# A change to a kernel

A Trainium2 kernel in raw Bass. Each change is traced through the code before it is run; then its result is given, and at the end why.

## The inputs

From the reference program:

~~~python
kernel_name = 'mk_audio_tower_d1_tok_audfeat512_r4_a30714'
~~~

The reference program's inputs, by name, type and shape:

~~~text
x: float32 [64, 375, 128]
L0_tok_W: float32 [128, 2048]
L0_tok_b: float32 [128]
L0_attn_w_qkv: float32 [128, 384]
L0_attn_w_out: float32 [128, 128]
L0_attn_b_out: float32 [128]
L0_ffn_w1: float32 [64, 128, 256]
L0_ffn_b1: float32 [64, 256]
L0_ffn_w2: float32 [64, 256, 128]
L0_ffn_b2: float32 [64, 128]
L0_ffn_router_w: float32 [128, 64]
L0_ffn_router_b: float32 [64]
~~~

## The kernel

This version passes the check below. Parts that the changes do not touch are left out, as marked.

~~~python
from contextlib import ExitStack
import concourse.bass as bass
from concourse import mybir
ALU = mybir.AluOpType
ACT = mybir.ActivationFunctionType
F32 = mybir.dt.float32
F32R = mybir.dt.float32r
AX_X = mybir.AxisListType.X
P = 128
EPS = 1e-5
PATCH, STRIDE = 16, 8
HEADS = 8
TOPK = 42
TAKEN = -2.0
def audio_tower(nc, x, tok_W, tok_b, w_qkv, w_out, b_out, w1, b1, w2, b2, router_w, router_b, out):
    B, T, D = x.shape
    E, _, H = w1.shape
    N = out.shape[1]
    M = N + 1
    HD = D // HEADS
    SCALE = float(HD) ** -0.5
    PAIRS = B // 2
    PN, PM = 2 * N, 2 * M
    TOK = B * N
    GP = 4
    GROUPS = PAIRS // GP
    GN = GP * PN
    TILES = TOK // P
    assert D == P and TOK % P == 0 and H == 2 * P and E * 2 == P and PATCH == 2 * STRIDE
    BLK = 512
    blocks = [(s, min(BLK, TOK - s)) for s in range(0, TOK, BLK)]
    NB = len(blocks)
    NG = NB // 2
    chunks = [(blocks[2 * c][0], blocks[2 * c][1] + blocks[2 * c + 1][1]) for c in range(NG)]
    HALVES = 2 * E
# ... lines 36 to 39 left out
    with ExitStack() as ctx:
        def sb(name, shape, dt=F32):
            return ctx.enter_context(nc.sbuf_tensor(name, shape, dt))
        def sem(name):
            return ctx.enter_context(nc.semaphore(name))
        ps = ctx.enter_context(nc.psum_tensor("ps", [P, 8, BLK], F32))
        ident = sb("ident", [P, P])
        ones_mean = sb("ones_mean", [P, P])
        ones_row = sb("ones_row", [1, P])
        eps_col = sb("eps_col", [P, 1])
        head_mask = sb("head_mask", [P, HEADS])
        parity_mask = sb("parity_mask", [PN, 2, HD])
# ... lines 52 to 55 left out
        rw_sb = sb("rw_sb", [P, E])
        rb_sb = sb("rb_sb", [1, E])
        b1_raw = sb("b1_raw", [P, P])
        b1T = sb("b1T", [P, HALVES])
        b2_sb = sb("b2_sb", [E, D])
        b1_col = sb("b1_col", [P, 4, 1])
        zeros2 = sb("zeros2", [P, 4])
        pool_tick = sb("pool_tick", [P, 1])
        hT = sb("hT", [P, TOK])
        xn = sb("xn", [P, TOK])[:, :]
        gbuf = sb("gbuf", [P, 2, TOK])
# ... lines 67 to 70 left out
        g_hi = parts_hi[:, 0:2 * TOK].rearrange("p (s n) -> p s n", s=2)
        g_lo = parts_lo[:, 0:2 * TOK].rearrange("p (s n) -> p s n", s=2)
        x_hi = sb("x_hi", [P, TOK], F32R)
        x_lo = sb("x_lo", [P, TOK], F32R)
        w_raw = sb("w_raw", [P, 2, 2 * H])
        w_hi = sb("w_hi", [P, 2, 2 * H], F32R)
        w_lo = sb("w_lo", [P, 2, 2 * H], F32R)
        gflat = gbuf[:, :, :].rearrange("p a b -> p (a b)")
        cflat = cbuf[:, :, :].rearrange("p a b -> p (a b)")
        xin = gflat[:, 0:GP * STRIDE * D].rearrange("p (a b) -> p a b", a=GP)
# ... lines 81 to 86 left out
        xc = cflat[:, LN0:LN0 + 2 * GN].rearrange("p (s n) -> p s n", s=2)
        sq = cflat[:, LN0 + 2 * GN:LN0 + 4 * GN].rearrange("p (s n) -> p s n", s=2)
        at = [0]
        def carve(cols):
            at[0] += cols
            return cflat[:, at[0] - cols:at[0]]
        q_st = carve(2 * 128).rearrange("p (s b n) -> p s b n", s=2, b=2)
        x_st = carve(2 * 4 * N).rearrange("p (s b c n) -> p s b c n", s=2, b=2, c=2)
        k_blk = carve(4 * HEADS * N).rearrange("p (s b h n) -> p s b h n", s=2, b=2, h=HEADS)
        v_blk = carve(8 * D).rearrange("p (s b d) -> p s b d", s=4, b=2)
        prob = carve(2 * HEADS * N).rearrange("p (s h n) -> p s h n", s=2, h=HEADS)
# ... lines 98 to 117 stand in the diff
        s_wraw = sem("s_wraw")
        s_wt = sem("s_wt")
        s_wt_hi = sem("s_wt_hi")
        s_wt_lo = sem("s_wt_lo")
        s_xzero = sem("s_xzero")
        s_xin = [sem(f"s_xin{p}") for p in range(GP)]
        s_xt = sem("s_xt")
        s_xt_hi = sem("s_xt_hi")
        s_xt_lo = sem("s_xt_lo")
# ... lines 127 to 139 stand in the diff
        w_hi_done = sem("w_hi_done")
        up_done = sem("up_done")
        gelu_done = sem("gelu_done")
        mul_done = sem("mul_done")
# ... lines 144 to 150 stand in the diff
        s_out = sem("s_out")
# ... lines 152 to 166 stand in the diff
        def _(sp):
# ... lines 168 to 177 stand in the diff
                frames(0, p)
            small = [(bias_cols[:, 0:1], tok_b.rearrange("(p a) -> p a", a=1)),
                     (bias_cols[:, 1:2], b_out.rearrange("(p a) -> p a", a=1)),
                     (wqkv_sb[:, :], w_qkv), (wout_sb[:, :], w_out), (rw_sb[:, :], router_w),
                     (rb_sb[:, :], router_b.rearrange("(a e) -> a e", a=1)),
                     (b1_raw[:, :], b1.rearrange("e (j h) -> (e j) h", j=2)), (b2_sb[:, :], b2)]
            for dst, src in small:
                sp.dma_start(dst, src).then_inc(s_small, 16)
            with sp.Fori(1, GROUPS) as g:
                for p in range(GP):
                    sp.wait_ge(s_xt, (g - 1) * XT_STEPS + 2 * p + 2)
                    frames(g, p)
            def weights(e, slot):
                sp.dma_start(w_raw[:, slot, 0:H], w1[bass.ds(e, 1), :, :].rearrange("a d h -> d (a h)")).then_inc(w_loaded[slot], 16)
                sp.dma_start(w_raw[:, slot, H:2 * H].rearrange("p (j d) -> p j d", j=2),
                             w2[bass.ds(e, 1), :, :].rearrange("a (j p) d -> p (a j) d", j=2)).then_inc(w_loaded[slot], 16)
            def combine(e, slot):
                sp.dma_start(cbuf[:, slot, :], comb_dram[bass.ds(e, 1), :].to_broadcast([P, TOK])).then_inc(c_loaded[slot], 16)
            for e in range(2):
                weights(e, e)
            sp.wait_ge(r_s["t"], TILES)
            sp.wait_ge(r_s["ct"], NB)
            sp.dma_start(comb_dram, combT).then_inc(r_s["dram"], 16)
            sp.wait_ge(r_s["dram"], 16)
            for e in range(2):
                combine(e, e)
            with sp.Fori(0, EX2) as i:
                for slot in range(2):
                    sp.wait_ge(w_split, 2 * i + slot + 1)
# ... lines 207 to 217 stand in the diff
            pool.memset(pool_tick[:, :], 0.0).then_inc(s_tick, 1)
            pool.memset(ident[:, :], 0.0).then_inc(s_const, 1)
            pool.memset(ones_mean[:, :], 1.0 / D).then_inc(s_const, 1)
            pool.memset(ones_row[:, :], 1.0).then_inc(s_const, 1)
            pool.memset(eps_col[:, :], EPS).then_inc(s_const, 1)
            pool.memset(head_mask[:, :], 1.0).then_inc(s_const, 1)
            pool.memset(parity_mask[:, :, :], 1.0).then_inc(s_const, 1)
            pool.memset(zeros2[:, :], 0.0).then_inc(s_const, 1)
# ... lines 226 to 228 left out
            pool.affine_select(out=head_mask[:, :], in_=head_mask[:, :], compare_op=ALU.is_ge, fill=0.0, base=0,
                               pattern=[[-HD, HEADS]], channel_multiplier=1).then_inc(s_const, 1)
            pool.affine_select(out=parity_mask[:, 0, :], in_=parity_mask[:, 0, :], compare_op=ALU.is_ge, fill=0.0,
                               base=N - 1, pattern=[[0, HD]], channel_multiplier=-1).then_inc(s_const, 1)
            pool.affine_select(out=parity_mask[:, 1, :], in_=parity_mask[:, 1, :], compare_op=ALU.is_ge, fill=0.0,
                               base=-N, pattern=[[0, HD]], channel_multiplier=1).then_inc(s_const, 1)
            pool.wait_ge(s_const, 11)
            pool.affine_select(out=head_mask[:, :], in_=head_mask[:, :], compare_op=ALU.is_ge, fill=0.0, base=HD - 1,
                               pattern=[[HD, HEADS]], channel_multiplier=-1).then_inc(s_const, 1)
            pool.wait_ge(ln[0]["xn"], GROUPS)
            pool.memset(q_st[:, :, :, :], 0.0).then_inc(at_s["zero"], 1)
            def stage(i, s):
                if s is not None:
                    src = xn[:, bass.ds(i * PN, PN)].rearrange("p (n b) -> p b n", b=2)
                    for c in range(2):
                        pool.tensor_copy(x_st[:, s, :, c, :], src).then_inc(at_s["xst"], 1)
            for s in range(2):
                stage(s, s)
            with pool.Fori(0, PAIRS // 2 - 1) as j:
# ... lines 248 to 253 stand in the diff
                if not first:
                    pool.wait_ge(s_tick, e - 1)
                    pool.wait_ge(down_done, (e - 1) * 2 * NG)
                    pool.tensor_tensor(pool_tick[:, :], eps_col[:, :], eps_col[:, :], ALU.add).then_inc(s_tick, 1)
                pool.tensor_copy(w_hi[:, slot, :], w_raw[:, slot, :]).then_inc(w_hi_done, 1)
                pool.wait_ge(w_hi_done, e + 1)
                pool.tensor_tensor(w_lo[:, slot, :], w_raw[:, slot, :], w_hi[:, slot, :].bitcast(F32),
                                   ALU.subtract).then_inc(w_split, 1)
# ... lines 262 to 267 left out
        def _(pe):
            pe.wait_ge(s_const, 12)
            pe.wait_ge(s_wraw, 16)
            Wv = W_raw[:, :].rearrange("e (d f) -> e f d", f=PATCH)
            for f in range(PATCH):
                mm = pe.transpose(ps[:, 4 + f // 4, f % 4 * P:(f % 4 + 1) * P], Wv[:, f, :], ident[:, :])
                if f % 4 == 3:
                    mm.then_inc(s_wt, 1)
# ... lines 276 to 282 stand in the diff
                    r = 4 * half + c
                    mm = pe.transpose(ps[:, k % 4, c * PM:(c + 1) * PM], xin[0:PM, p, r * D:(r + 1) * D],
                                      ident[0:PM, 0:PM])
                mm.then_inc(s_xt, 1)
            def embed(g, f, slot):
                r, s = f % STRIDE, f // STRIDE
                hi = xT_hi[:, slot, r, :, 2 * s:2 * s + PN]
# ... lines 290 to 293 left out
                mm = pe.matmul(o, WT_hi[:, f, :], hi, start=False, stop=(f == PATCH - 1))
# ... lines 295 to 317 left out
            pe.wait_ge(s_wt_lo, 4)
            tokens(0, 0, first=True)
            with pe.Fori(0, GROUPS // 2 - 1) as j:
                tokens(2 * j + 1, 1)
                tokens(2 * j + 2, 0)
# ... lines 323 to 359 stand in the diff
                for b in range(2):
                    mm = pe.matmul(ps[0:PN, s, 2 * PN + b * D:2 * PN + (b + 1) * D], x_st[:, s, b, :, :],
                                   wqkv_sb[:, 2 * D:3 * D], start=True, stop=True)
                mm.then_inc(at_s["qk"], 1)
            def scores(i, s, first):
                pe.wait_ge(at_s["k"], i + 1)
                if not first:
                    pe.wait_ge(at_s["sub"], i - 1)
                for b in range(2):
                    mm = pe.matmul(ps[64 * b:64 * b + 64, 2 + s, 0:HEADS * N], q_st[:, s, b, :], k_blk[:, s, b, :, :],
# ... lines 370 to 376 stand in the diff
                    mm = pe.transpose(ps[0:PN, 4, c * P:(c + 1) * P], prob[:, s, 2 * c:2 * c + 2, :], ident[:, :])
                mm.then_inc(at_s["t"], 1)
            def weigh(i, s, vs, first):
                pe.wait_ge(at_s["pt"], i + 1)
                if not first:
# ... lines 382 to 390 stand in the diff
                if not first:
                    pe.wait_ge(at_s["res"], i)
                pe.matmul(ps[:, 6, 0:PN], wout_sb[:, :], o_st[:, s, :], start=True, stop=True).then_inc(at_s["pr"], 1)
            def attend(i, q, t=None):
                if runs(t, 0):
                    project_in(i, q % 2, t in (0, 1))
                if runs(t, 4):
                    project_out(i - 4, q % 2, t == 4)
                if runs(t, 1):
                    scores(i - 1, (q - 1) % 2, t in (1, 2))
                if runs(t, 3):
# ... lines 402 to 427 stand in the diff
                if free:
                    pe.wait_ge(gelu_done, k0 + t - 1)
                cols = slice(j * P, (j + 1) * P)
                o = ps[:, 6 + t % 2, 0:n]
# ... lines 432 to 438 stand in the diff
                    pe.wait_ge(lo_done, m0 + t // 2 + 1)
                cols = slice(H + j * P, H + (j + 1) * P)
# ... lines 441 to 448 stand in the diff
                    if t == 0 and q % 2 == 0:
                        pe.wait_ge(w_split, (n + 2) // 2 if isinstance(n, int) else n[1])
                    nn = n if isinstance(n, int) else n[0]
                    up(nn * NB, t, (q // 2, q % 2), True)
# ... lines 453 to 478 stand in the diff
                act.wait_ge(s_wt, c + 1)
                act.activation(WT_hi[:, 4 * c:4 * c + 4, :], ps[:, 4 + c, :].rearrange("p (f e) -> p f e", f=4),
                               ACT.Copy).then_inc(s_wt_hi, 1)
            def frames_hi(g, k, slot):
                act.wait_ge(s_xt, g * XT_STEPS + k + 1)
                p, half = k // 2, k % 2
                act.activation(xT_hi[:, slot, 4 * half:4 * half + 4, p, :],
                               ps[:, k % 4, 0:4 * PM].rearrange("p (r m) -> p r m", r=4), ACT.Copy).then_inc(s_xt_hi, 1)
            def tokens_out(g, slot):
                act.wait_ge(s_tok, g + 1)
                act.activation(hT[:, bass.ds(g * GN, GN)], ps[:, 4 + slot, 0:GN], ACT.Identity,
                               bias=bias_cols[:, 0:1]).then_inc(s_tok_out, 1)
# ... lines 491 to 509 left out
            tokens(0, 0, first=True)
            with act.Fori(0, GROUPS // 2 - 1) as j:
                tokens(2 * j + 1, 1)
                tokens(2 * j + 2, 0)
            tokens(GROUPS - 1, 1, last=True)
# ... lines 515 to 549 stand in the diff
                                   ACT.Copy).then_inc(at_s["pt"], 1)
                if runs(t, 1):
# ... lines 552 to 572 stand in the diff
                act.activation(gbuf[:, gs, s:s + m], ps[:, 6 + t % 2, 0:m], ACT.Gelu,
                               bias=b1_col[:, b, :]).then_inc(gelu_done, 1)
            def high(m, c, gs, free):
                s, n = chunks[c]
                act.wait_ge(mul_done, m + 1)
                if free:
                    act.wait_ge(down_done, m + 1 - 2 * NG)
                act.activation(g_hi[:, gs, s:s + n], gbuf[:, gs, s:s + n], ACT.Copy).then_inc(hi_done, 1)
            def step(n, gs, first, early, q=None):
                b = n if q is None else q
                if b % 2 == 0:
                    act.wait_ge(b1_ready, n // 2 + 1 if q is None else 2 * i + q // 2 + 1)
                for c in range(NG):
                    if not early:
                        act.wait_ge(lo_done, (n - 2) * NG + c + 1)
                    gelu(n, 2 * c, gs, b)
                    gelu(n, 2 * c + 1, gs, b)
                    if c == 0:
                        if not first:
# ... lines 592 to 598 stand in the diff
            with act.Fori(1, HALVES // 4) as i:
# ... lines 600 to 612 stand in the diff
            for c in range(4):
                dve.wait_ge(s_wt_hi, c + 1)
                dve.tensor_tensor(WT_lo[:, 4 * c:4 * c + 4, :], ps[:, 4 + c, :].rearrange("p (f e) -> p f e", f=4),
                                  WT_hi[:, 4 * c:4 * c + 4, :].bitcast(F32), ALU.subtract).then_inc(s_wt_lo, 1)
            def frames_lo(g, k, slot):
                dve.wait_ge(s_xt_hi, g * XT_STEPS + k + 1)
                p, half = k // 2, k % 2
                rows = slice(4 * half, 4 * half + 4)
                dve.tensor_tensor(xT_lo[:, slot, rows, p, :], ps[:, k % 4, 0:4 * PM].rearrange("p (r m) -> p r m", r=4),
                                  xT_hi[:, slot, rows, p, :].bitcast(F32), ALU.subtract).then_inc(s_xt_lo, 1)
            def centre1(g, slot):
                dve.wait_ge(ln[0]["mean"], g + 1)
# ... lines 625 to 648 left out
            with dve.Fori(1, GROUPS // 2 - 1) as j:
                tokens(2 * j + 1, 1)
                tokens(2 * j + 2, 0)
            tokens(GROUPS - 1, 1, last=True)
            inverse1(GROUPS - 2, 0)
            normal1(GROUPS - 2, 0)
# ... lines 655 to 733 stand in the diff
                op.then_inc(r_s["dve"], 1)
            def chained():
                dve.wait_ge(r_s["dve"], count[0])
            def wide(v):
                return v.rearrange("p (t a) -> p t a", a=1).to_broadcast([P, TILES, E])
            logits = ps[:, 0:3, :].rearrange("p b (t e) -> p (b t) e", e=E)[:, 0:TILES, :]
            dve.wait_ge(r_s["lg"], 1)
            chain(dve.reduce_max(rmax, logits, AX_X))
            chained()
            chain(dve.tensor_tensor(rp, logits, wide(rmax), ALU.subtract))
# ... lines 744 to 758 stand in the diff
                chain(op)
                chained()
                if rnd == ROUNDS - 1:
                    chain(dve.memset(rtop[:, :, LASTDROP:8], TAKEN))
                    chained()
                for t in range(TILES):
                    op = dve.match_replace(rs[:, t, :], rtop[:, t, :], rs[:, t, :], TAKEN)
                chain(op)
                chained()
            dve.wait_ge(r_s["act"], 2)
# ... lines 769 to 777 left out
            def mul(m, c, gs, cs, loaded):
                s, n = chunks[c]
                if loaded is not None:
                    dve.wait_ge(c_loaded[cs], loaded)
                dve.wait_ge(gelu_done, 2 * m + 2)
                dve.tensor_tensor(gbuf[:, gs, s:s + n], gbuf[:, gs, s:s + n], cbuf[:, cs, s:s + n],
                                  ALU.mult).then_inc(mul_done, 1)
            def low(m, c, gs):
                s, n = chunks[c]
# ... lines 787 to 795 stand in the diff
                        hidden_biases(e + 1, 1 - q // 2)
                    mul(n * NG + c, c, q % 2, q // 2, loaded if c == 0 and q % 2 == 0 else None)
                    if c:
# ... lines 799 to 806 stand in the diff
                for q in range(4):
                    step(4 * i + q, q, 16 * i + 16, False, 2 * i + q // 2)
            for q in range(4):
# ... lines 810 to 816 stand in the diff
    import numpy as np
    import concourse.bacc as bacc
    from concourse.bass_utils import run_bass_kernel_spmd
    nc = bacc.Bacc("TRN2", target_bir_lowering=False, num_devices=1)
# ... lines 821 to 831 left out
~~~

## The check

Each version is built for the chip and then run in the instruction-level simulator with its race detector on. The run must end, and the outputs must be finite and agree with the reference within bounds. A version can fail by a data race, a semaphore race, a deadlock, NaN or inf, wrong values, a read of memory that it has not written, or a refusal by the build. The simulator fills memory that was never written with NaN and refuses most reads of bytes that still belong to an earlier tile. The race detector takes semaphore waits and drains, with what follows from them, as order. Queue order serves between TensorE's matmuls and transposes, except in the row-tile case below; on another engine it does not order a compute instruction's write after an earlier compute instruction's read, whatever the distance. It also counts as data races, when nothing orders them, two engines on one PSUM bank and 32-partition quadrant, reads included; two matmuls from different row tiles of one tiling mode into one bank and quadrant; and two Pool instructions in which different Q7 cores both read or both write the same 16 partitions, the cores being counted from each operand's start partition. A wait on an engine's compute instruction covers its earlier compute instructions. Most reads of SBUF or PSUM bytes last written under another tensor's name are refused, padding included.

## Change 1, to the kernel above

~~~diff
--- before.py
+++ after.py
@@ -98,20 +98,18 @@
         pT = carve(8 * P).rearrange("p (s c n) -> p s c n", s=2, c=4)
         assert at[0] <= 2 * TOK
         o_st = gflat[:, 0:2 * PN].rearrange("p (s n) -> p s n", s=2)
-        smax = gflat[:, 256:256 + 2 * HEADS].rearrange("p (s h) -> p s h", s=2)
-        ssum = gflat[:, 288:288 + 2 * HEADS].rearrange("p (s h) -> p s h", s=2)
+        o_rec = gflat[:, 2 * PN:3 * PN]
+        smax = gflat[:, 320:320 + 2 * HEADS].rearrange("p (s h) -> p s h", s=2)
+        xc2, sq2 = (gflat[:, TOK + k * GN:TOK + (k + 1) * GN] for k in range(2))
         RW = TILES * E
         rp = cflat[:, 0:RW].rearrange("p (t e) -> p t e", e=E)
         re = cflat[:, RW:2 * RW].rearrange("p (t e) -> p t e", e=E)
         rs = cflat[:, 2 * RW:3 * RW].rearrange("p (t e) -> p t e", e=E)
-        rtop = gflat[:, 0:8 * TILES].rearrange("p (t k) -> p t k", k=8)
-        rmax = gflat[:, 256:256 + TILES]
-        rsum = gflat[:, 288:288 + TILES]
-        pmax = gflat[:, 320:320 + TILES]
-        combT = gflat[0:E, 384:384 + TOK]
+        rtop = cflat[:, 3 * RW:3 * RW + 8 * TILES].rearrange("p (t k) -> p t k", k=8)
+        rmax, rinv, rneg, rsum = (cflat[:, 3 * RW + (8 + k) * TILES:3 * RW + (9 + k) * TILES] for k in range(4))
+        combT = gbuf[0:E, 1, :]
         yT = gflat[:, 0:TOK]
-        y_st = cflat[:, 0:PAIRS * D].rearrange("p (a d) -> p a d", d=D)
-        assert PAIRS * D <= 2 * TOK
+        y_st = cflat[:, 0:TOK].rearrange("p (t d) -> p t d", d=D)
         s_const = sem("s_const")
         s_bias = sem("s_bias")
         s_small = sem("s_small")
@@ -127,13 +125,14 @@
         s_tok = sem("s_tok")
         s_tok_out = sem("s_tok_out")
         ln = [{k: sem(f"s_ln{a}_{k}") for k in ("mean", "xc", "sq", "var", "sd", "rs", "xn")} for a in range(2)]
-        at_s = {k: sem(f"s_at_{k}") for k in ("xst", "qk", "q", "k", "v", "vm", "s", "mx", "sub", "exp", "sum", "rec", "p",
-                                              "t", "pt", "o", "ost", "pr", "res", "zero")}
-        r_s = {k: sem(f"s_r_{k}") for k in ("xh", "lg", "dve", "act", "t", "ct", "dram")}
+        at_s = {k: sem(f"s_at_{k}") for k in ("xst", "qk", "q", "k", "vm", "s", "mx", "sub", "exp", "t", "pt", "o", "rec",
+                                              "ost", "pr", "res", "zero")}
+        r_s = {k: sem(f"s_r_{k}") for k in ("xh", "lg", "dve", "act", "neg", "t", "ct", "dram", "b2")}
         s_b1t = sem("s_b1t")
         s_b1 = sem("s_b1")
         w_loaded = [sem(f"w_loaded{s}") for s in range(2)]
         c_loaded = [sem(f"c_loaded{s}") for s in range(2)]
+        s_acc = sem("s_acc")
         w_split = sem("w_split")
         s_tick = sem("s_tick")
         b1_ready = sem("b1_ready")
@@ -144,7 +143,6 @@
         hi_done = sem("hi_done")
         lo_done = sem("lo_done")
         down_done = sem("down_done")
-        s_acc = sem("s_acc")
         s_y = sem("s_y")
         s_yt = sem("s_yt")
         s_yst = sem("s_yst")
@@ -152,15 +150,20 @@
         LAG = 4
         def runs(t, lag):
             return t is None or lag <= t < PAIRS + lag
-        def turns(eng, attend):
-            for t in range(LAG):
+        def turns(eng, attend, norm):
+            for t in range(2 * GP):
                 attend(t, t % 4, t)
-            with eng.Fori(1, PAIRS // 4) as j:
+            with eng.Fori(2, GROUPS) as j:
                 for q in range(4):
                     attend(4 * j + q, q)
+                    norm(j - 2, q)
             for t in range(PAIRS, PAIRS + LAG):
                 attend(t, t % 4, t)
+                norm(GROUPS - 2, t % 4)
+            for q in range(4):
+                norm(GROUPS - 1, q)
         block = ctx.enter_context(nc.Block())
+        OUT_TILES = [(t, min(t + 4, TILES)) for t in range(0, TILES, 4)]
         XT_STEPS = 2 * GP
         EX2 = E // 2 - 1
         @block.sync
@@ -168,10 +171,12 @@
             nc_ = sp
             nc_.dma_start(W_raw[:, :], tok_W).then_inc(s_wraw, 16)
             sp.wait_ge(s_xzero, 1)
+            SPLIT = 32
             def frames(g, p):
                 pair = g * GP + p
                 rows = x[bass.ds(2 * pair, 2), 0:N * STRIDE, :].rearrange("b (m r) d -> m b (r d)", r=STRIDE)
-                sp.dma_start(xin[0:PN, p, :], rows).then_inc(s_xin[p], 16)
+                sp.dma_start(xin[0:2 * SPLIT, p, :], rows[0:SPLIT, :, :]).then_inc(s_xin[p], 16)
+                sp.dma_start(xin[2 * SPLIT:PN, p, :], rows[SPLIT:N, :, :]).then_inc(s_xin[p], 16)
                 rest = x[bass.ds(2 * pair, 2), N * STRIDE:T, :].rearrange("b r d -> b (r d)")
                 sp.dma_start(xin[PN:PM, p, 0:(T - N * STRIDE) * D], rest).then_inc(s_xin[p], 16)
             for p in range(GP):
@@ -207,11 +212,11 @@
                     weights(2 * i + 2 + slot, slot)
                     sp.wait_ge(mul_done, (2 * i + slot + 1) * 2 * NG)
                     combine(2 * i + 2 + slot, slot)
-            for p in range(PAIRS):
-                if p % 4 == 0:
-                    sp.wait_ge(s_yst, p // 4 + 1)
-                sp.dma_start(out[2 * p:2 * p + 2, :, :].rearrange("b n d -> n b d"), y_st[0:PN, p, :]).then_inc(s_out, 16)
-            sp.wait_ge(s_out, 16 * PAIRS)
+            rows = out.rearrange("b n d -> (b n) d").rearrange("(t p) d -> p t d", p=P)
+            for c, (t0, t1) in enumerate(OUT_TILES):
+                sp.wait_ge(s_yst, c + 1)
+                sp.dma_start(rows[:, t0:t1, :], y_st[:, t0:t1, :]).then_inc(s_out, 16)
+            sp.wait_ge(s_out, 16 * len(OUT_TILES))
         @block.gpsimd
         def _(pool):
             pool.memset(gflat[:, 0:GP * STRIDE * D], 0.0).then_inc(s_xzero, 1)
@@ -248,6 +253,8 @@
                 for s in range(2):
                     pool.wait_ge(at_s["qk"], 2 * j + s + 1)
                     stage(2 * j + 2 + s, s)
+            pool.wait_ge(r_s["xh"], 1)
+            pool.tensor_tensor(x_lo[:, :], xn, x_hi[:, :].bitcast(F32), ALU.subtract).then_inc(r_s["xh"], 1)
             def split(e, slot, use):
                 first = isinstance(use, int)
                 pool.wait_ge(w_loaded[slot], 32 * (use + 1))
@@ -276,7 +283,7 @@
             def transpose_frames(g, k, first):
                 p, half = k // 2, k % 2
                 if half == 0:
-                    pe.wait_ge(s_xin[p], 32 * (g + 1))
+                    pe.wait_ge(s_xin[p], 48 * (g + 1))
                 if not (first and k < 4):
                     pe.wait_ge(s_xt_lo, g * XT_STEPS + k - 3)
                 for c in range(4):
@@ -323,37 +330,12 @@
             tokens(GROUPS - 1, 1, last=True)
             mean1(GROUPS - 1)
             var1(GROUPS - 1, 1)
-            def layer_norm(a):
-                pe.wait_ge(at_s["res"], PAIRS)
-                def mean(g, slot, free):
-                    if free is not None:
-                        pe.wait_ge(ln[a]["xc"], free)
-                    pe.matmul(ps[:, slot, 0:GN], ones_mean[:, :], hT[:, bass.ds(g * GN, GN)],
-                              start=True, stop=True).then_inc(ln[a]["mean"], 1)
-                def var(g, slot, free):
-                    pe.wait_ge(ln[a]["sq"], g + 1)
-                    if free is not None:
-                        pe.wait_ge(ln[a]["sd"], free)
-                    pe.matmul(ps[:, 2 + slot, 0:GN], ones_mean[:, :], sq[:, slot, :],
-                              start=True, stop=True).then_inc(ln[a]["var"], 1)
-                mean(0, 0, None)
-                mean(1, 1, None)
-                var(0, 0, None)
-                mean(2, 0, 1)
-                var(1, 1, None)
-                mean(3, 1, 2)
-                with pe.Fori(1, GROUPS // 2 - 1) as j:
-                    for s in range(2):
-                        var(2 * j + s, s, 2 * j + s - 1)
-                        mean(2 * j + 2 + s, s, 2 * j + 1 + s)
-                for g in (GROUPS - 2, GROUPS - 1):
-                    var(g, g % 2, g - 1)
             pe.wait_ge(s_small, 16 * 8)
             pe.wait_ge(ln[0]["xn"], GROUPS)
             def project_in(i, s, first):
                 tok = xn[:, bass.ds(i * PN, PN)]
                 if not first:
-                    pe.wait_ge(at_s["vm"], i - 1)
+                    pe.wait_ge(at_s["k"], i - 1)
                 pe.matmul(ps[:, s, 0:PN], wqkv_sb[:, 0:D], tok, start=True, stop=True)
                 pe.matmul(ps[:, s, PN:2 * PN], wqkv_sb[:, D:2 * D], tok, start=True, stop=True)
                 pe.wait_ge(at_s["xst"], 2 * i + 2)
@@ -370,7 +352,7 @@
                                    start=True, stop=True)
                 mm.then_inc(at_s["s"], 1)
             def flip(i, s, first):
-                pe.wait_ge(at_s["p"], i + 1)
+                pe.wait_ge(at_s["exp"], i + 1)
                 if not first:
                     pe.wait_ge(at_s["pt"], i)
                 for c in range(4):
@@ -382,9 +364,10 @@
                     pe.wait_ge(at_s["ost"], i)
                 for c in range(4):
                     for b in range(2):
-                        mm = pe.matmul(ps[32 * c:32 * c + 32, 5, b * N:(b + 1) * N],
-                                       v_blk[0:PN, vs, b, 32 * c:32 * c + 32],
-                                       pT[0:PN, s, c, 64 * b:64 * b + N], start=True, stop=True)
+                        rows, cols, p_bc = slice(32 * c, 32 * c + 32), slice(b * N, (b + 1) * N), pT[0:PN, s, c, 64 * b:64 * b + N]
+                        pe.matmul(ps[rows, 5, cols], v_blk[0:PN, vs, b, rows], p_bc, start=True, stop=True)
+                        mm = pe.matmul(ps[rows, 5, 128 + b * N:128 + (b + 1) * N], parity_mask[0:PN, :, :], p_bc,
+                                       start=True, stop=True)
                 mm.then_inc(at_s["o"], 1)
             def project_out(i, s, first):
                 pe.wait_ge(at_s["ost"], i + 1)
@@ -402,26 +385,25 @@
                     weigh(i - 3, (q - 3) % 2, (q - 3) % 4, t == 3)
                 if runs(t, 2):
                     flip(i - 2, q % 2, t == 2)
-            turns(pe, attend)
-            layer_norm(1)
+            def norm(g, q):
+                if q == 0:
+                    pe.wait_ge(at_s["res"], GP * (g + 1))
+                    pe.matmul(ps[:, 7, 0:GN], ones_mean[:, :], hT[:, bass.ds(g * GN, GN)],
+                              start=True, stop=True).then_inc(ln[1]["mean"], 1)
+                if q == 2:
+                    pe.wait_ge(ln[1]["sq"], g + 1)
+                    pe.matmul(ps[:, 7, 0:GN], ones_mean[:, :], sq2, start=True, stop=True).then_inc(ln[1]["var"], 1)
+            turns(pe, attend, norm)
             pe.wait_ge(ln[1]["xn"], GROUPS)
-            for t in range(TILES):
-                o = ps[:, t // 8, t % 8 * E:(t % 8 + 1) * E]
-                pe.matmul(o, xn[:, t * P:(t + 1) * P], rw_sb[:, :], start=True, stop=False)
-                mm = pe.matmul(o, ones_row[:, :], rb_sb[:, :], start=False, stop=True)
+            for c in range(0, TILES, 8):
+                n = min(8, TILES - c)
+                pe.matmul(ps[:, c // 8, 0:n * E], ones_row[:, :], rb_sb[:, :].rearrange("p (a e) -> p a e", a=1)
+                          .to_broadcast([1, n, E]), start=True, stop=False, skip_group_check=True)
+                for t in range(c, c + n):
+                    mm = pe.matmul(ps[:, c // 8, (t - c) * E:(t - c + 1) * E], xn[:, t * P:(t + 1) * P], rw_sb[:, :],
+                                   start=False, stop=(t == c + n - 1), skip_group_check=True)
             mm.then_inc(r_s["lg"], 1)
             pe.transpose(ps[:, 3, 0:P], b1_raw[:, :], ident[:, :]).then_inc(s_b1t, 1)
-            pe.wait_ge(r_s["dve"], RDVE)
-            for t in range(TILES):
-                bank = 4 + t // 4 % 2
-                if t >= 8 and t % 4 == 0:
-                    pe.wait_ge(r_s["ct"], t // 4 - 1)
-                pe.transpose(ps[0:E, bank, t % 4 * P:(t % 4 + 1) * P], re[:, t, :], ident[:, :]).then_inc(r_s["t"], 1)
-            pe.wait_ge(r_s["ct"], NB)
-            for t, (s, n) in enumerate(blocks):
-                pe.matmul(ps[:, t, 0:n], b2_sb[:, :], combT[:, s:s + n], start=True, stop=False, skip_group_check=True)
-            pe.wait_ge(s_b1, 1)
-            pe.wait_ge(r_s["xh"], 2)
             def up(k0, t, w, free):
                 s, n = blocks[t]
                 slot, j = w
@@ -432,7 +414,7 @@
                 pe.matmul(o, w_hi[:, slot, cols], x_lo[:, s:s + n], start=True, stop=False)
                 pe.matmul(o, w_lo[:, slot, cols], x_hi[:, s:s + n], start=False, stop=False)
                 pe.matmul(o, w_hi[:, slot, cols], x_hi[:, s:s + n], start=False, stop=True).then_inc(up_done, 1)
-            def down(m0, t, w, gs):
+            def down(m0, t, w, gs, last=False):
                 s, n = blocks[t]
                 slot, j = w
                 if t % 2 == 0:
@@ -441,8 +423,10 @@
                 o = ps[:, t, 0:n]
                 pe.matmul(o, w_hi[:, slot, cols], g_lo[:, gs, s:s + n], start=False, stop=False, skip_group_check=True)
                 pe.matmul(o, w_lo[:, slot, cols], g_hi[:, gs, s:s + n], start=False, stop=False, skip_group_check=True)
-                mm = pe.matmul(o, w_hi[:, slot, cols], g_hi[:, gs, s:s + n], start=False, stop=False, skip_group_check=True)
-                if t % 2 == 1:
+                mm = pe.matmul(o, w_hi[:, slot, cols], g_hi[:, gs, s:s + n], start=False, stop=last, skip_group_check=True)
+                if last:
+                    mm.then_inc(s_acc, 1)
+                elif t % 2 == 1:
                     mm.then_inc(down_done, 1)
             def step(n, q):
                 for t in range(NB):
@@ -453,26 +437,31 @@
                     pq = (q - 1) % 4
                     down((nn - 1) * NG, t, (pq // 2, pq % 2), pq % 2)
             pe.wait_ge(w_split, 1)
+            pe.wait_ge(r_s["xh"], 2)
             for t in range(NB):
                 up(0, t, (0, 0), t >= 2)
+            pe.wait_ge(r_s["dve"], RDVE)
+            for t in range(TILES):
+                bank = t // 4
+                pe.transpose(ps[0:E, bank, t % 4 * P:(t % 4 + 1) * P], re[:, t, :], ident[:, :]).then_inc(r_s["t"], 1)
+            pe.wait_ge(r_s["ct"], NB)
+            for t, (s, n) in enumerate(blocks):
+                mm = pe.matmul(ps[:, t, 0:n], b2_sb[:, :], combT[:, s:s + n], start=True, stop=False, skip_group_check=True)
+            mm.then_inc(r_s["b2"], 1)
             with pe.Fori(0, EX2) as i:
                 for q in range(4):
                     step((4 * i + 1 + q, 2 * i + (q + 3) // 2), (1 + q) % 4)
             for n in range(4 * EX2 + 1, HALVES):
                 step(n, n % 4)
             for t in range(NB):
-                down((HALVES - 1) * NG, t, (1, 1), 1)
-            for t, (s, n) in enumerate(blocks):
-                pe.matmul(ps[:, t, 0:n], ident[:, :], hT[:, s:s + n], start=False, stop=True,
-                          skip_group_check=True).then_inc(s_acc, 1)
-            for p in range(PAIRS):
-                if p % 4 == 0:
-                    pe.wait_ge(s_y, NB if p == 0 else NB)
-                    if p >= 8:
-                        pe.wait_ge(s_yst, p // 4 - 1)
-                mm = pe.transpose(ps[0:PN, 6 + p // 4 % 2, p % 4 * D:(p % 4 + 1) * D], yT[:, p * PN:(p + 1) * PN], ident[:, :])
-                if p % 4 == 3:
-                    mm.then_inc(s_yt, 1)
+                down((HALVES - 1) * NG, t, (1, 1), 1, last=True)
+            for c, (t0, t1) in enumerate(OUT_TILES):
+                pe.wait_ge(s_y, -(-t1 * P // GN))
+                if c >= 2:
+                    pe.wait_ge(s_yst, c - 1)
+                for t in range(t0, t1):
+                    mm = pe.transpose(ps[:, 6 + c % 2, (t - t0) * P:(t - t0 + 1) * P], yT[:, t * P:(t + 1) * P], ident[:, :])
+                mm.then_inc(s_yt, 1)
         @block.scalar
         def _(act):
             for c in range(4):
@@ -515,35 +504,18 @@
             tokens_out(GROUPS - 1, 1)
             square1(GROUPS - 1, 1)
             root1(GROUPS - 1, 1)
-            def layer_norm(a):
-                def square(g, slot, free):
-                    act.wait_ge(ln[a]["xc"], g + 1)
-                    if free is not None:
-                        act.wait_ge(ln[a]["var"], free)
-                    act.activation(sq[:, slot, :], xc[:, slot, :], ACT.Square).then_inc(ln[a]["sq"], 1)
-                def root(g, slot):
-                    act.wait_ge(ln[a]["var"], g + 1)
-                    act.activation(sq[:, slot, :], ps[:, 2 + slot, 0:GN], ACT.Sqrt, bias=eps_col[:, :]).then_inc(ln[a]["sd"], 1)
-                square(0, 0, None)
-                square(1, 1, None)
-                with act.Fori(0, GROUPS // 2 - 1) as j:
-                    for s in range(2):
-                        root(2 * j + s, s)
-                        act.wait_ge(ln[a]["xn"], 2 * j + s + 1)
-                        square(2 * j + 2 + s, s, None)
-                for s in range(2):
-                    root(GROUPS - 2 + s, s)
             act.wait_ge(at_s["zero"], 1)
             def attend(i, q, t=None):
                 if runs(t, 0):
                     act.wait_ge(at_s["qk"], i + 1)
                     s = q % 2
                     act.activation(q_st[:, s, :, 0:N], ps[:, s, 0:PN].rearrange("p (n b) -> p b n", b=2),
-                                   ACT.Copy, scale=SCALE).then_inc(at_s["q"], 1)
-                if runs(t, 3):
-                    act.wait_ge(at_s["o"], i - 2)
-                    act.activation(o_st[:, (q - 3) % 2, :].rearrange("p (n b) -> p b n", b=2),
-                                   ps[:, 5, 0:PN].rearrange("p (b n) -> p b n", b=2), ACT.Copy).then_inc(at_s["ost"], 1)
+                                   ACT.Copy, scale=SCALE)
+                    src = ps[0:PN, s, 2 * PN:2 * PN + 2 * D].rearrange("p (c u d) -> p c u d", u=2, d=HD)
+                    dst = v_blk[0:PN, q, :, :].rearrange("p b (c u d) -> p (b c) u d", u=2, d=HD)
+                    for u in range(2):
+                        op = act.activation(dst[:, :, u, :], src[:, :, u, :], ACT.Copy, scale=parity_mask[0:PN, u, 0:1])
+                    op.then_inc(at_s["q"], 1)
                 if runs(t, 2):
                     act.wait_ge(at_s["t"], i - 1)
                     act.activation(pT[0:PN, q % 2, :, :], ps[0:PN, 4, :].rearrange("p (c n) -> p c n", c=4),
@@ -552,21 +524,26 @@
                     act.wait_ge(at_s["sub"], i)
                     s = (q - 1) % 2
                     act.activation(prob[:, s, :, :], prob[:, s, :, :], ACT.Exp).then_inc(at_s["exp"], 1)
-            turns(act, attend)
-            layer_norm(1)
+            def norm(g, q):
+                if q == 1:
+                    act.wait_ge(ln[1]["xc"], g + 1)
+                    act.activation(sq2, xc2, ACT.Square).then_inc(ln[1]["sq"], 1)
+                if q == 2:
+                    act.wait_ge(ln[1]["var"], g + 1)
+                    act.activation(sq2, ps[:, 7, 0:GN], ACT.Sqrt, bias=eps_col[:, :]).then_inc(ln[1]["sd"], 1)
+            turns(act, attend, norm)
             act.wait_ge(ln[1]["xn"], GROUPS)
             act.activation(x_hi[:, :], xn, ACT.Copy).then_inc(r_s["xh"], 1)
             act.wait_ge(r_s["dve"], 2)
-            act.activation(rp[:, :, :], rp[:, :, :], ACT.Exp).then_inc(r_s["act"], 1)
+            act.activation(rp, rp, ACT.Exp).then_inc(r_s["act"], 1)
+            act.wait_ge(r_s["act"], 1)
+            act.activation(rs[:, :, ::-1], rp, ACT.Copy, scale=-1.0).then_inc(r_s["neg"], 1)
             act.wait_ge(s_b1t, 1)
             act.activation(b1T[:, :], ps[:, 3, 0:P], ACT.Copy).then_inc(s_b1, 1)
-            act.wait_ge(r_s["dve"], 7)
-            act.activation(re[:, :, :], re[:, :, :], ACT.Exp).then_inc(r_s["act"], 1)
-            for t, (s, n) in enumerate(blocks):
-                act.wait_ge(r_s["t"], min(4 * t + 4, TILES))
-                act.activation(combT[:, s:s + n], ps[0:E, 4 + t % 2, 0:n], ACT.Copy).then_inc(r_s["ct"], 1)
-            act.wait_ge(r_s["dram"], 16)
-            act.wait_ge(up_done, 1)
+            act.wait_ge(r_s["dve"], 5)
+            for t in range(TILES):
+                op = act.activation(re[:, t, :], rp[:, t, :], ACT.Exp, scale=rinv[:, t:t + 1], bias=rneg[:, t:t + 1])
+            op.then_inc(r_s["act"], 1)
             def gelu(n, t, gs, b):
                 s, m = blocks[t]
                 act.wait_ge(up_done, n * NB + t + 1)
@@ -592,7 +569,16 @@
                             high(n * NG - 1, NG - 1, 1 - gs, b >= 3 or q is not None)
                     else:
                         high(n * NG + c - 1, c - 1, gs, not early)
-            step(0, 0, True, True)
+            act.wait_ge(b1_ready, 1)
+            for t in range(NB):
+                gelu(0, t, 0, 0)
+            for t, (s, n) in enumerate(blocks):
+                act.wait_ge(r_s["t"], min(4 * t + 4, TILES))
+                act.activation(combT[:, s:s + n], ps[0:E, t, 0:n], ACT.Copy).then_inc(r_s["ct"], 1)
+            for c in range(NG - 1):
+                high(c, c, 0, False)
+            act.wait_ge(r_s["dram"], 16)
+            act.wait_ge(r_s["b2"], 1)
             step(1, 1, False, True)
             step(2, 0, False, False)
             step(3, 1, False, False)
@@ -600,13 +586,9 @@
                 for q in range(4):
                     step(4 * i + q, q % 2, False, False, q)
             high(HALVES * NG - 1, NG - 1, 1, True)
-            for t in range(NB):
-                s, n = blocks[t]
-                act.wait_ge(s_acc, t + 1)
-                act.activation(yT[:, s:s + n], ps[:, t, 0:n], ACT.Copy).then_inc(s_y, 1)
-            for c in range(PAIRS // 4):
+            for c, (t0, t1) in enumerate(OUT_TILES):
                 act.wait_ge(s_yt, c + 1)
-                act.activation(y_st[0:PN, 4 * c:4 * c + 4, :], ps[0:PN, 6 + c % 2, :].rearrange("p (a d) -> p a d", a=4),
+                act.activation(y_st[:, t0:t1, :], ps[:, 6 + c % 2, 0:(t1 - t0) * P].rearrange("p (t d) -> p t d", d=D),
                                ACT.Copy).then_inc(s_yst, 1)
         @block.vector
         def _(dve):
@@ -655,79 +637,59 @@
             centre1(GROUPS - 1, 1)
             inverse1(GROUPS - 1, 1)
             normal1(GROUPS - 1, 1)
-            def layer_norm(a):
-                def centre(g, slot):
-                    dve.wait_ge(ln[a]["mean"], g + 1)
-                    dve.tensor_tensor(xc[:, slot, :], hT[:, bass.ds(g * GN, GN)], ps[:, slot, 0:GN],
-                                      ALU.subtract).then_inc(ln[a]["xc"], 1)
-                def scale(g, slot):
-                    dve.wait_ge(ln[a]["sd"], g + 1)
-                    dve.reciprocal(sq[:, slot, :], sq[:, slot, :]).then_inc(ln[a]["rs"], 1)
-                    dve.wait_ge(ln[a]["rs"], g + 1)
-                    dve.tensor_tensor(xn[:, bass.ds(g * GN, GN)], xc[:, slot, :], sq[:, slot, :],
-                                      ALU.mult).then_inc(ln[a]["xn"], 1)
-                centre(0, 0)
-                centre(1, 1)
-                with dve.Fori(0, GROUPS // 2 - 1) as j:
-                    for s in range(2):
-                        scale(2 * j + s, s)
-                        dve.wait_ge(ln[a]["xn"], 2 * j + s + 1)
-                        centre(2 * j + 2 + s, s)
-                for s in range(2):
-                    scale(GROUPS - 2 + s, s)
             dve.wait_ge(s_const, 12)
             dve.wait_ge(ln[0]["xn"], GROUPS)
             def wide_heads(v):
                 return v.rearrange("p (h a) -> p h a", a=1).to_broadcast([P, HEADS, N])
-            def mask(i, s, vs):
+            def mask(i, s):
                 dve.wait_ge(at_s["q"], i + 1)
                 for b in range(2):
                     src = ps[:, s, PN:2 * PN].rearrange("p (n b) -> p b n", b=2)[:, b:b + 1, :]
                     op = dve.tensor_tensor(k_blk[:, s, b, :, :], src.to_broadcast([P, HEADS, N]),
                                            wide_heads(head_mask[:, :]), ALU.mult)
                 op.then_inc(at_s["k"], 1)
-                op = dve.tensor_tensor(v_blk[0:PN, vs, :, :].rearrange("p b (c d) -> p (b c) d", d=2 * HD),
-                                       ps[0:PN, s, 2 * PN:2 * PN + 2 * D].rearrange("p (c d) -> p c d", d=2 * HD),
-                                       parity_mask[:, :, :].rearrange("p (o u) d -> p o (u d)", o=1)
-                                       .to_broadcast([PN, HEADS, 2 * HD]), ALU.mult)
-                op.then_inc(at_s["vm"], 1)
             def shift(i, s):
                 sc = ps[:, 2 + s, 0:HEADS * N].rearrange("p (h n) -> p h n", h=HEADS)
                 dve.wait_ge(at_s["s"], i + 1)
                 dve.reduce_max(smax[:, s, :], sc, AX_X).then_inc(at_s["mx"], 1)
                 dve.wait_ge(at_s["mx"], i + 1)
                 dve.tensor_tensor(prob[:, s, :, :], sc, wide_heads(smax[:, s, :]), ALU.subtract).then_inc(at_s["sub"], 1)
-            def total(i, s):
-                dve.wait_ge(at_s["exp"], i + 1)
-                dve.reduce_sum(ssum[:, s, :], prob[:, s, :, :], AX_X).then_inc(at_s["sum"], 1)
-                dve.wait_ge(at_s["sum"], i + 1)
-                dve.reciprocal(ssum[:, s, :], ssum[:, s, :]).then_inc(at_s["rec"], 1)
-            def share(i, s):
+            def finish(i, s):
+                dve.wait_ge(at_s["o"], i + 1)
+                dve.reciprocal(o_rec, ps[:, 5, 128:128 + PN]).then_inc(at_s["rec"], 1)
                 dve.wait_ge(at_s["rec"], i + 1)
-                dve.tensor_tensor(prob[:, s, :, :], prob[:, s, :, :], wide_heads(ssum[:, s, :]),
-                                  ALU.mult).then_inc(at_s["p"], 1)
+                dve.tensor_tensor(o_st[:, s, :].rearrange("p (n b) -> p b n", b=2),
+                                  ps[:, 5, 0:PN].rearrange("p (b n) -> p b n", b=2),
+                                  o_rec.rearrange("p (b n) -> p b n", b=2), ALU.mult).then_inc(at_s["ost"], 1)
             def residual(i):
                 dve.wait_ge(at_s["pr"], i + 1)
                 own = hT[:, bass.ds(i * PN, PN)]
                 dve.scalar_tensor_tensor(out=own, in0=ps[:, 6, 0:PN], scalar=bias_cols[:, 1:2], in1=own,
                                          op0=ALU.add, op1=ALU.add).then_inc(at_s["res"], 1)
             def attend(i, q, t=None):
-                if runs(t, 2):
-                    total(i - 2, q % 2)
-                if runs(t, 2):
-                    share(i - 2, q % 2)
-                if runs(t, 0):
-                    mask(i, q % 2, q)
                 if runs(t, 4):
                     residual(i - 4)
+                if runs(t, 0):
+                    mask(i, q % 2)
+                if runs(t, 3):
+                    finish(i - 3, (q - 3) % 2)
                 if runs(t, 1):
                     if t is None or t > 3:
                         dve.wait_ge(at_s["t"], i - 2)
                     shift(i - 1, (q - 1) % 2)
-            turns(dve, attend)
-            layer_norm(1)
-            dve.wait_ge(r_s["xh"], 1)
-            dve.tensor_tensor(x_lo[:, :], xn, x_hi[:, :].bitcast(F32), ALU.subtract).then_inc(r_s["xh"], 1)
+            def norm(g, q):
+                if q == 0:
+                    dve.wait_ge(ln[1]["mean"], g + 1)
+                    dve.tensor_tensor(xc2, hT[:, bass.ds(g * GN, GN)], ps[:, 7, 0:GN], ALU.subtract).then_inc(ln[1]["xc"], 1)
+                if q == 3:
+                    dve.wait_ge(ln[1]["sd"], g + 1)
+                    dve.reciprocal(sq2, sq2).then_inc(ln[1]["rs"], 1)
+                    dve.wait_ge(ln[1]["rs"], g + 1)
+                    dve.tensor_tensor(xn[:, bass.ds(g * GN, GN)], xc2, sq2, ALU.mult).then_inc(ln[1]["xn"], 1)
+            turns(dve, attend, norm)
+            def hidden_biases(e, slot):
+                dve.tensor_tensor(b1_col[:, 2 * slot:2 * slot + 2, 0], b1T[:, bass.ds(2 * e, 2)], zeros2[:, 0:2],
+                                  ALU.add).then_inc(b1_ready, 1)
             count = [0]
             def chain(op):
                 count[0] += 1
@@ -744,15 +706,12 @@
             dve.wait_ge(r_s["act"], 1)
             chain(dve.reduce_sum(rsum, rp, AX_X))
             chained()
-            chain(dve.reciprocal(rsum, rsum))
+            chain(dve.reciprocal(rinv, rsum))
             chained()
-            chain(dve.tensor_tensor(rp, rp, wide(rsum), ALU.mult))
-            chained()
-            chain(dve.reduce_max(pmax, rp, AX_X))
-            chained()
-            chain(dve.tensor_tensor(re, rp, wide(pmax), ALU.subtract))
-            chain(dve.tensor_scalar(rs[:, :, ::-1], rp, -1.0, None, ALU.mult))
-            chained()
+            chain(dve.tensor_scalar(rneg, rinv, -1.0, None, ALU.mult))
+            dve.wait_ge(s_b1, 1)
+            hidden_biases(0, 0)
+            dve.wait_ge(r_s["neg"], 1)
             for rnd in range(ROUNDS):
                 for t in range(TILES):
                     op = dve.max(rtop[:, t, :], rs[:, t, :])
@@ -787,9 +746,6 @@
                 dve.wait_ge(hi_done, m + 1)
                 dve.tensor_tensor(g_lo[:, gs, s:s + n], gbuf[:, gs, s:s + n], g_hi[:, gs, s:s + n].bitcast(F32),
                                   ALU.subtract).then_inc(lo_done, 1)
-            def hidden_biases(e, slot):
-                dve.tensor_tensor(b1_col[:, 2 * slot:2 * slot + 2, 0], b1T[:, bass.ds(2 * e, 2)], zeros2[:, 0:2],
-                                  ALU.add).then_inc(b1_ready, 1)
             def step(n, q, loaded, first, e=None):
                 for c in range(NG):
                     if c == 1 and q % 2 == 0 and e is not None:
@@ -799,8 +755,6 @@
                         low(n * NG + c - 1, c - 1, q % 2)
                     elif not first:
                         low(n * NG - 1, NG - 1, 1 - q % 2)
-            dve.wait_ge(s_b1, 1)
-            hidden_biases(0, 0)
             for n in range(4):
                 step(n, n, 16, n == 0, n // 2)
             with dve.Fori(1, HALVES // 4 - 1) as i:
@@ -810,7 +764,14 @@
                 n = HALVES - 4 + q
                 step(n, q, 16 * (n // 4) + 16, False, n // 2 if q < 2 else None)
             low(HALVES * NG - 1, NG - 1, 1)
-RDVE = 8 + 7 + 4
+            total = ps[:, 0:NB, :].rearrange("p b n -> p (b n)")
+            for g in range(GROUPS):
+                cols = slice(g * GN, (g + 1) * GN)
+                dve.wait_ge(s_acc, (g + 1) * GN // BLK + 1 if g < GROUPS - 1 else NB)
+                dve.tensor_tensor(yT[:, cols].rearrange("p (a b n) -> p a b n", a=GP, b=2),
+                                  total[:, cols].rearrange("p (a n b) -> p a b n", a=GP, b=2),
+                                  hT[:, cols].rearrange("p (a n b) -> p a b n", a=GP, b=2), ALU.add).then_inc(s_y, 1)
+RDVE = 5 + 7 + 4
 _INS = ["x", "L0_tok_W", "L0_tok_b", "L0_attn_w_qkv", "L0_attn_w_out", "L0_attn_b_out", "L0_ffn_w1", "L0_ffn_b1",
         "L0_ffn_w2", "L0_ffn_b2", "L0_ffn_router_w", "L0_ffn_router_b"]
 def kernel(**inputs):
~~~

### Trace

1. Hunks in order.
   - Views: `o_rec`, `smax` at column 320, `xc2`/`sq2` at `gflat[:, TOK...]`, router scratch in `cflat`, `combT = gbuf[0:E, 1, :]`, `y_st` by tiles.
   - Semaphores: several dropped; `r_s["neg"]`, `r_s["b2"]` added; `s_acc` moved.
   - `turns`: eight unrolled turns, loop 2..GROUPS-1 with `norm(j - 2, q)`, tail with `norm(GROUPS - 2, t % 4)`, then `norm(GROUPS - 1, q)`.
   - SP: three frame DMAs per pair (wait 48), tiled output. Pool: `x_lo`.
   - PE: `layer_norm(1)` becomes `norm` on bank 7; softmax sums into bank 5 columns 128 and up; router bias first; the first `up` before the router transposes; `last=True` stops.
   - ACT: V masking, `norm`, reversed negated copy, per-tile exp, reordered first step, tiled output.
   - DVE: `finish`, `norm`, shorter router chain, final add with `hT`.

2. Frames. Each slot now gets 3 x 16 = 48, and PE waits `48 * (g + 1)`. The next group's DMAs follow `s_xt` for that slot, so no increment of a later group can fill the count. This closes.

3. V masking on ACT. Could `v_blk[q]` be rewritten while weigh(i-4) reads it? PE issues weigh(i-4) in turn i-1, before project_in(i), whose last matmul increments `qk`. ACT waits `qk >= i + 1`, which covers it. DVE's `mask` reads the same bank only after `q >= i + 1`, carried by the last of the V copies, so ACT and DVE do not meet there. PE rewrites that bank after `k >= i - 1`. The masks are 0 or 1 in [PN, 1] scale operands, legal on ScalarE.

4. `finish`. The denominator matmul uses `parity_mask` [PN, 32] as weights, giving each head's sum on its own 16 rows in bank 5 columns 128 to 128+2N. DVE waits `o`, takes the reciprocal, waits `rec`, multiplies. Is `o_rec` rewritten safely at turn PAIRS+2, where `shift` no longer runs? finish(PAIRS-1) waits `o >= PAIRS`, and PE's weigh(PAIRS-1) waited `ost >= PAIRS - 1`, which is the earlier reader. This closes.

5. `norm` inside the loop. Take turn group j, g = j-2.
   - PE q=0 waits `res >= 4(j-1)`, writes the mean to bank 7. DVE reads it into `xc2`, ACT squares into `sq2`, PE q=2 waits `sq` and writes the variance to bank 7. ACT waits `var` and takes the root from bank 7. DVE q=3 waits `sd`, then writes `xn`.
   - Does the mean of g+1 wait for ACT's root of g? PE's attend(4j+4) contains flip(4j+2), which waits `exp >= 4j+3`. ACT issues that exp in attend(4j+3), after its root at q=2. A wait covers the engine's earlier instructions, so the root's read is covered.
   - DVE rewrites `xc2` in norm(g+1, 0), after reading it in norm(g, 3). Queue order does not serve here. In attend(4j+4) the `shift` waits `mx >= 4j+4`, on a DVE instruction issued after the `xn` multiply. That covers the read.
   - Pool reads of `xn` for these pairs are behind `xst`, awaited by PE before the mean. This closes too.

6. The tail needs its own walk, since the covering waits come from `flip` and `shift`. `runs(t, 2)` needs t < PAIRS+2 and `runs(t, 1)` needs t < PAIRS+1.
   - PE, turn PAIRS: attend, then mean(GROUPS-2) into bank 7.
   - PE, turn PAIRS+1: flip(PAIRS-1) waits `exp >= PAIRS`.
   - PE, turn PAIRS+2: project_out(PAIRS-2), weigh(PAIRS-1), then `ln[1]["sq"] >= GROUPS-1` and the variance matmul into `ps[:, 7, 0:GN]`, raising `var` to GROUPS-1.
   - PE, turn PAIRS+3: only project_out(PAIRS-1): waits `ost >= PAIRS`, `res >= PAIRS-1`. norm(GROUPS-2, 3) is empty on PE.
   - PE, norm(GROUPS-1, 0): `pe.wait_ge(at_s["res"], GP * (g + 1))`, that is PAIRS, then the mean matmul into `ps[:, 7, 0:GN]` again.
   - ACT, turn PAIRS+2: attend does nothing; it waits `var >= GROUPS-1` and runs `act.activation(sq2, ps[:, 7, 0:GN], ACT.Sqrt, ...)`, raising `sd` to GROUPS-1.

7. Does any of PE's waits after that variance matmul depend on this root? `ost` = PAIRS comes from finish(PAIRS-1), in DVE's turn PAIRS+2, resting on `o` from PE. `res` = PAIRS comes from residual(PAIRS-1) in DVE's attend(PAIRS+3), resting on `pr` from PE. DVE's first wait on `sd >= GROUPS-1` stands in norm(GROUPS-2, 3), which comes after attend(PAIRS+3), so after that residual. ACT has no instruction later than the root that PE waits for before the mean matmul of norm(GROUPS-1, 0). So PE may write bank 7 while ACT still reads the variance from it: same bank, same quadrants, same columns, nothing between. The removed `layer_norm` carried exactly this wait, `pe.wait_ge(ln[a]["sd"], free)`. The Trainium skill's PSUM page says the hardware does not arbitrate such a meeting; it raises `PSUM_COLLISION` and reads come back wrong.

8. The same spot on DVE. norm(GROUPS-2, 3) ends with the `xn` multiply, which reads `xc2`; norm(GROUPS-1, 0) writes `xc2` after `mean >= GROUPS`. That mean rests on `res >= PAIRS`, an increment older than the multiply, and no `mx` or `rec` wait lies between. The old code had `dve.wait_ge(ln[a]["xn"], ...)` before its `centre`. This write after read is also unordered.

9. Router. `chain` counts reach 5, then 7 and 4 as before, giving RDVE. With the maximum of e equal to 1, `exp(rp * rinv - rinv)` equals exp(p - pmax). ACT's copy into `rs` waits `act >= 1`, and DVE waits `neg`. Left-out lines 769 to 777 hold the last four counts and are not judged.

10. First expert step. ACT runs four or more `gelu` into slot 0 once `b1_ready` is up; DVE raises it after `s_b1`, which ACT raises before waiting `dve >= 5`. No cycle. `combT` in slot 1 is protected from gelu of step 1 by `r_s["dram"]` and `r_s["b2"]`. Pool's `x_lo` follows `xh >= 1`, and PE waits 2. These close.

11. Output. DVE waits `s_acc` per block covering a group, PE waits `s_y` by `ceil(t1 * P / GN)`, and bank 6/7 reuse waits `s_yst >= c - 1`. No stall appears.

12. Weighing. No refusal and no cycle came out of the printed lines. Two unordered pairs at the tail of `turns` exist on every schedule: PE's mean(GROUPS-1) against ACT's root read of bank 7, met first, and DVE's rewrite of `xc2` second. The loop is safe only through `flip` and `shift`, which have stopped by then. The forecast is a data race on PSUM bank 7.

Verdict before the run: it fails with a data race (chance of passing: 4 in 100).

### Result

The version failed with a data race.

~~~text
PsumBankConflict: PSUM bank conflict (core 0): PE WRITE(ps) and the earlier Activation READ(ps) both use PSUM bank 7, partitions 0-31, and nothing orders them: the earlier instruction is Activation instruction #266 and engine PE is only synchronized with Activation instructions through #265.
Prior Instruction I-2198 : ACT Activation wait:S[s_ln1_var]>=7 out=[dt.float32@gbuf_set+3312:[[5888, 128], [1, 368]]] in=[dt.float32@ps_set+3584:[[4096, 128], [1, 368]], dt.float32@eps_col_set:[[1, 128], [1, 1]], 1, 0] func=ActivationFunctionType.Sqrt  update:S[s_ln1_sd]++1
Current Instruction I-1350 :  PE Matmult wait:S[s_at_res]>=32 out=[dt.float32@ps_set+3584:[[4096, 128], [1, 368]]] in=[dt.float32@hT_set+2576:[[2944, 128], [1, 368]], dt.float32@ones_mean_set:[[128, 128], [1, 128]]] start_tensor_calc=True stop_tensor_calc=True tile_size=(128, 128) tile_position=(0, 0)  update:S[s_ln1_mean]++1
~~~

## Trying a fix

Steps 6 and 7 of the trace found this fault. The current PE Matmult, waiting `s_at_res` >= 32, is mean(GROUPS-1); the prior Sqrt, waiting `s_ln1_var` >= 7, is root(GROUPS-2). PE is synchronized through Activation #265, and the root is #266. PE needs `sd`; DVE needs `xn` before rewriting `xc2`.

~~~diff
--- before.py
+++ after.py
@@ -394,4 +394,6 @@
                     pe.wait_ge(ln[1]["sq"], g + 1)
                     pe.matmul(ps[:, 7, 0:GN], ones_mean[:, :], sq2, start=True, stop=True).then_inc(ln[1]["var"], 1)
+                if q == 3:
+                    pe.wait_ge(ln[1]["sd"], g + 1)
             turns(pe, attend, norm)
             pe.wait_ge(ln[1]["xn"], GROUPS)
@@ -687,4 +689,5 @@
                     dve.wait_ge(ln[1]["rs"], g + 1)
                     dve.tensor_tensor(xn[:, bass.ds(g * GN, GN)], xc2, sq2, ALU.mult).then_inc(ln[1]["xn"], 1)
+                    dve.wait_ge(ln[1]["xn"], g + 1)
             turns(dve, attend, norm)
             def hidden_biases(e, slot):
~~~

PE's wait `sd >= g + 1` puts each root before the next mean, and DVE's wait on `xn` puts the multiply's read before the next `xc2` write. The root needs only the variance matmul that PE issued at q == 2, so no cycle arises. Both counts start at 1. The remaining risk is a fault after the tail that the first one hid, likely in the router or output code; the printed lines there show none. Chance of passing: 84 in 100.

The patched version passed the check.

The pass bears out that the PE wait on `sd` orders the Sqrt's read of bank 7 before the next mean; the version was not run on a chip. It cures the fault. The `xn` wait for `xc2` was never tested alone. In the loop both waits repeat order that `flip` and `shift` give later, so PE and DVE give up some freedom to enter the next turn early. The whole change is kept.

## Why change 1 failed

The deciding rule is that two engines on one PSUM bank and 32-partition quadrant need an order between them; it stands in the check's own terms and in the Trainium skill's PSUM page. Before the change the old `layer_norm` kept means in banks 0 and 1 and variances in 2 and 3, so a mean never met a root's read, and `pe.wait_ge(ln[a]["sd"], free)` guarded variance reuse. On a chip an overlap raises `PSUM_COLLISION` and can corrupt the read; how often the timing overlaps was not tried.

The trace in hindsight. The forecast before the first run was right. Steps 6 and 7 decided it, by following PE's waits past the last `flip` to the unguarded mean; the message names that very pair. Step 12's "only through `flip` and `shift`" is too narrow: in the loop `weigh`'s wait on `pt` also covers the root, and `finish`'s wait on `rec` also covers the `xn` multiply. Neither is issued again between that root or multiply and the rewrite in the tail, so the forecast stands. Step 9 left the last four router counts to unprinted lines. The second fault, step 8's rewrite of `xc2`, is not named by the message; the patched version orders it as well, so no run shows it by itself. That version's pass, with frames, `finish`, router and output unchanged, agrees with steps 2, 4, 9, 10 and 11 finding no fault there.

To carry over. When a standalone phase with its own bank-reuse waits is interleaved into a pipelined loop, check in the drain turns which wait still orders each rewrite of a shared PSUM bank or buffer after its last read, because the pipeline waits that covered it may have stopped.
